# A change to a kernel

A Trainium2 kernel in raw Bass. Each change is traced through the code before it is run; then its result is given, and at the end why.

## The inputs

The reference program's inputs, by name, type and shape:

~~~text
x: float32 [2, 256, 128]
ctx_1024: float32 [2, 512, 128]
mask_1x1xSxS2_ik0: int32 [1, 1, 256, 512]
L0_attn_in_proj_weight: float32 [384, 128]
L0_attn_in_proj_bias: float32 [384]
L0_attn_rel_pos_keys: float32 [33, 128]
L0_attn_out_w: float32 [128, 128]
L0_attn_out_b: float32 [128]
L0_xattn_wq: float32 [128, 128]
L0_xattn_bq: float32 [128]
L0_xattn_wk: float32 [128, 128]
L0_xattn_bk: float32 [128]
L0_xattn_wv: float32 [128, 128]
L0_xattn_bv: float32 [128]
L0_xattn_wo: float32 [128, 128]
L0_xattn_bo: float32 [128]
L0_ffn_gate_w: float32 [128, 8]
L0_ffn_gate_b: float32 [8]
L0_ffn_w1: float32 [8, 128, 512]
L0_ffn_b1: float32 [8, 512]
L0_ffn_w2: float32 [8, 512, 128]
L0_ffn_b2: float32 [8, 128]
L0_ffn_ws1: float32 [128, 512]
L0_ffn_bs1: float32 [512]
L0_ffn_ws2: float32 [512, 128]
L0_ffn_bs2: float32 [128]
~~~

## The kernel

This version passes the check below. Parts that the changes do not touch are left out, as marked.

~~~python
from contextlib import ExitStack
import concourse.bass as bass
from concourse import mybir
F32 = mybir.dt.float32
F32R = mybir.dt.float32r
BF16 = mybir.dt.bfloat16
I32 = mybir.dt.int32
U32 = mybir.dt.uint32
ALU = mybir.AluOpType
ACT = mybir.ActivationFunctionType
AX = mybir.AxisListType
P = 128
B = 2
S = 256
SK = 512
H = 16
D = P // H
NT = B * S // P
QT = S // P
KT = SK // P
E = 8
EX = E + 1
HID = 512
HC = HID // P
GH = 4
NG = H // GH
QROWS = 32
KROWS = 2 + 3 * D
VROWS = 16
STEPS = B * NG
LN_EPS = 1e-5
HEAD_SCALE = float(D) ** -0.5
NEG = -1e9
# ... lines 34 to 39 stand in the diff
_at = 0
for _name, _n in (("in_b", 3 * P), ("rel", 3 * D), ("out_b", P), ("bq", P), ("bv", P), ("bo", P),
                  ("gate_b", E), ("iota", E), ("e", 4), ("minus_half", 4)):
    ROW[_name] = (_at, _at + _n)
    _at += _n
ROW_N = _at
COL = {}
_at = 0
for _name, _n in (("ident", P), ("out_w", P), ("wq", P), ("wo", P), ("gate_w", E), ("b1", EX * HC), ("bk", 1)):
# ... lines 49 to 55 stand in the diff
        def sem(name):
            return ctx.enter_context(nc.semaphore(name))
        def views(region, *shapes):
            out, at = [], 0
            for shape in shapes:
                n = 1
                for k in shape:
                    n *= k
                v = region[:, at:at + n]
                names = "abcd"[:len(shape)]
                if len(shape) > 1:
                    v = v.rearrange(f"p ({' '.join(names)}) -> p {' '.join(names)}", **dict(zip(names, shape)))
                out.append(v)
                at += n
            assert at <= region.shape[1]
            return out
        region_p = sb("region_p", [P, 2 * GH * KT * S])
        region_m = sb("region_m", [P, QT * SK + B * PROJ_W])
        region_n = sb("region_n", [P, QT * SK])
        region_x = sb("region_x", [P, B * S + PROJ_W])
        region_j = sb("region_j", [P, 4 * SK // 2])
# ... lines 77 to 86 left out
        b2r = sb("b2r", [EX, P])
        msk, bias_qkkv = views(region_m, (QT, SK), (B, PROJ_W))
        msk = msk.bitcast(I32)
        w1s = sb("w1s", [P, EX, HID])
        w2s = sb("w2s", [P, EX, HC, P])
# ... lines 92 to 95 left out
        ident = cl("ident")
# ... lines 97 to 106 left out
        res = sb("res", [P, NT, P])
        stats = sb("stats", [P, NT, 6])
        mv = sb("mv", [P, NT, 2])
        vare = sb("vare", [P, NT])
        rstd = sb("rstd", [P, NT])
# ... lines 112 to 123 left out
        kx = sb("kx", [P, NG, GH, B * SK], F32R)
        vx = sb("vx", [P, B * KT, H, VROWS])
        qf = sb("qf", [P, NT, P])
        qx = sb("qx", [P, NT, H, QROWS])
        qx_t = sb("qx_t", [P, NG, NT * P], F32R)
        qm_t = sb("qm_t", [P, 2, S], F32R)
# ... lines 130 to 135 left out
        x2, x2_t = views(region_n, (NT, P), (B, S))
        logit = sb("logit", [P, NT, E])
        top = sb("top", [P, NT, 8])
        topi = sb("topi", [P, NT, 8], U32)
        topf = sb("topf", [P, NT, 2])
        gap = sb("gap", [P, NT])
        e2 = sb("e2", [P, NT])
        den = sb("den", [P, NT])
# ... lines 144 to 155 stand in the diff
        in_x, in_mask, in_w1, in_w2, in_b2 = sem("in_x"), sem("in_mask"), sem("in_w1"), sem("in_w2"), sem("in_b2")
        ones_ready, in_ones, heads_done, kx_rows, out_done = sem("ones_ready"), sem("in_ones"), sem("heads_done"), sem("kx_rows"), sem("out_done")
# ... lines 158 to 165 stand in the diff
        kt_ready, kt_taken = sem("kt_ready"), sem("kt_taken")
        v_ready, v_taken = sem("v_ready"), sem("v_taken")
        kx_zero_v, kx_zero_g, kx_zero_a, vx_pad = sem("kx_zero_v"), sem("kx_zero_g"), sem("kx_zero_a"), sem("vx_pad")
        kl_ready, identb_ready = sem("kl_ready"), sem("identb_ready")
        mbias_ready, mt_ready, mt_taken = sem("mbias_ready"), sem("mt_ready"), sem("mt_taken")
        qx_ready, qxt_ready, qxt_taken = sem("qx_ready"), sem("qxt_ready"), sem("qxt_taken")
        turn_full, turn_free = sem("turn_full"), sem("turn_free")
        s_ready, max_done, negmax_ready = sem("s_ready"), sem("max_done"), sem("negmax_ready")
        st_ready, exp_done = sem("st_ready"), sem("exp_done")
        pv_ready, pv_taken, pv_zero = sem("pv_ready"), sem("pv_taken"), sem("pv_zero")
        x2_ready, comb_ready = sem("x2_ready"), sem("comb_ready")
        gap_ready, e2_ready = sem("gap_ready"), sem("e2_ready")
        up_ready, gelu_done, down_done, acc_done = sem("up_ready"), sem("gelu_done"), sem("down_done"), sem("acc_done")
        fin_ready = sem("fin_ready")
        warm_ready = sem("warm_ready")
        v_chain, g_chain = sem("v_chain"), sem("g_chain")
        inside = {(0, 2): "att_t1", (1, 0): "out_w1", (1, 3): "x1_t1", (2, 0): "q1", (2, 2): "qt2", (2, 3): "qt3",
                  (3, 0): "o0", (6, 0): "att2_t0", (6, 1): "wo0", (7, 0): "x2_t0", (7, 1): "gate0", (7, 3): "o6"}
        for i in range(3, STEPS):
            inside[i, 2] = f"o{i - 2}"
        turns = ["att_t0", "out_w0", "x1_t0", "q0", "qm0"]
        for i in range(STEPS):
# ... lines 188 to 199 stand in the diff
        @block.sync
        def _(sp):
            sp.dma_start(xw[:, :], x_t_w).then_inc(in_xw, 16)
            sp.dma_start(cw[:, :], ctx_w).then_inc(in_cw, 16)
            sp.dma_start(col[:, :], cols).then_inc(in_col, 16)
            sp.dma_start(xtok[:, :, :], x_tok).then_inc(in_x, 16)
            sp.dma_start(msk[:, :, :], mask).then_inc(in_mask, 16)
            sp.wait_ge(ones_ready, 1)
            sp.wait_ge(kx_zero_v, 1)
            sp.wait_ge(kx_zero_a, 1)
            sp.wait_ge(kx_zero_g, 1)
            for g in range(GH):
                sp.dma_start(kx[32 * g:32 * g + 2, :, g, :].bitcast(F32),
                             ones[0:2, :].unsqueeze(1).broadcast_to([2, NG, B * SK])).then_inc(in_ones, 16)
            parts = heads.rearrange("h d j n -> (h d) j n")
            sp.wait_ge(kt_taken, 4)
            for j in (0, 2):
                sp.dma_start(parts[:, j, :], kh_[:, :]).then_inc(heads_done, 16)
            sp.wait_ge(kl_ready, 1)
            sp.dma_start(parts[:, 1, :], kl_[:, :]).then_inc(heads_done, 16)
            sp.wait_ge(heads_done, 16 * 3)
            for g in range(GH):
                sp.dma_start(kx[32 * g + 2:32 * g + KROWS, :, g, :].bitcast(F32),
                             heads.rearrange("(a g) d j n -> g (d j) a n", g=GH)[g]).then_inc(kx_rows, 16)
            sp.dma_start(w1s[:, :, :], w1).then_inc(in_w1, 16)
# ... lines 225 to 230 stand in the diff
            sp.wait_ge(out_done, 16 * B)
        @block.gpsimd
        def _(pool):
            pool.memset(ones[0:2, :], 1.0).then_inc(ones_ready, 1)
            pool.memset(kx[:, 2:4, :, :].bitcast(F32), 0.0).then_inc(kx_zero_g, 1)
            pool.wait_ge(in_row, 16)
            pool.wait_ge(in_x, 16)
            pool.tensor_tensor(xb[:, :, :], xtok[:, :, :], rw("out_b").unsqueeze(1).broadcast_to([P, NT, P]),
                               ALU.add).then_inc(xb_ready, 1)
# ... lines 240 to 242 left out
            pool.tensor_tensor(kl[:, :], kf[:, :], kh[:, :].bitcast(F32), ALU.subtract).then_inc(kl_ready, 1)
            pool.memset(qx[:, :, :, 0:2], 0.0).then_inc(qx_pad, 1)
            pool.memset(qx[:, :, :, 2 + 3 * D:QROWS], 0.0).then_inc(qx_pad, 1)
            pool.memset(vx[:, :, :, D:D + 1], 1.0).then_inc(vx_pad, 1)
            pool.memset(vx[:, :, :, D + 1:VROWS], 0.0).then_inc(vx_pad, 1)
            pool.memset(comb[:, :, E:EX], 1.0).then_inc(vx_pad, 1)
            def inv_sqrt(k, t0):
                pool.wait_ge(var_ready, k)
                pool.tensor_tensor(rstd[:, t0:t0 + 2], vare[:, t0:t0 + 2], rw("minus_half")[:, 0:2], ALU.pow)\
                    .then_inc(rstd_ready, 1)
            def router_exp(b):
# ... lines 254 to 277 stand in the diff
            act.dma_start(row[:, :], rows).then_inc(in_row, 16)
            act.wait_ge(kx_zero_v, 1)
            act.activation(kx[:, 1, :, :], kx[:, 0, :, :].bitcast(F32), ACT.Copy).then_inc(kx_zero_a, 1)
            act.wait_ge(in_col, 16)
            for b in range(B):
                act.wait_ge(kt_ready, b + 1)
                act.activation(kf[:, b * SK:(b + 1) * SK], bank[4 + b][:, :], ACT.Identity, bias=cl("bk"))\
                    .then_inc(kt_taken, 1)
                act.activation(kh[:, b * SK:(b + 1) * SK], bank[4 + b][:, :], ACT.Identity, bias=cl("bk"))\
                    .then_inc(kt_taken, 1)
            def self_exp(t):
                act.wait_ge(sd_ready, t + 1)
                act.activation(se[:, t, :, :], sd[:, t, :, :], ACT.Exp, scale=HEAD_SCALE).then_inc(se_ready, 1)
# ... lines 291 to 300 stand in the diff
                act.wait_ge(pv_ready, i + 1)
                act.activation(ot[:, i % 2, :], bank[6][:, 0:S], ACT.Copy).then_inc(pv_taken, 1)
            self_exp(0)
            take("att_t0", att_t[:, 0:S], turn[:, 0:S])
            for half in range(2):
                act.wait_ge(mt_ready, half + 1)
                act.activation(mbias_t[:, 2 * half:2 * half + 2, :].rearrange("p k q -> p (k q)"),
                               bank[1 + 2 * half][:, :], ACT.Copy).then_inc(mt_taken, 1)
# ... lines 309 to 315 left out
            for i in range(STEPS):
                for g in range(GH):
                    n = GH * i + g
                    act.wait_ge(st_ready, n + 1)
                    if i >= 2:
                        act.wait_ge(pv_ready, i - 1)
# ... lines 322 to 328 left out
                    if what == "att_t1":
                        take(what, att_t[:, S:2 * S], turn[:, 0:S])
                    if what == "x1_t1":
                        take(what, x1_t[:, S:2 * S], turn[:, 0:S])
                    if what in ("qt2", "qt3"):
                        pair = int(what[2]) - 2
                        take(what, qx_t[:, 2 * pair:2 * pair + 2, S:2 * S],
                             turn[:, :].rearrange("p (a q) -> p a q", a=2))
                    if what == "att2_t0":
# ... lines 338 to 369 stand in the diff
                if turn_no[what]:
                    pe.wait_ge(turn_free, turn_no[what])
            pe.wait_ge(warm_ready, 1)
            for k in range(WARM):
                pe.matmul(turn[:, 0:P], ident_b[:, :], ident_b[:, :], start=True, stop=True)
# ... lines 375 to 385 left out
            for b in range(B):
                if b == 1:
                    pe.wait_ge(qkv_taken, 1)
                for k in range(KT):
                    mm = pe.matmul(bank[6 * (1 - b)][:, k * P:(k + 1) * P],
# ... lines 391 to 393 left out
            def masks_t():
                pe.wait_ge(mbias_ready, QT)
                pe.wait_ge(qkv_taken, NT)
                for half in range(2):
                    for k in range(2):
                        for q in range(QT):
                            kt = 2 * half + k
                            mm = pe.transpose(bank[1 + 2 * half][:, (k * QT + q) * P:(k * QT + q + 1) * P],
                                              mbias[:, q, kt * P:(kt + 1) * P], ident)
                    mm.then_inc(mt_ready, 1)
            def turn_tiles(what, src, b):
                turn_begin(what)
                for q in range(QT):
                    mm = pe.transpose(turn[:, q * P:(q + 1) * P], src[:, 2 * b + q, :], ident)
                mm.then_inc(turn_full, 1)
            def turn_product(what, lhs, rhs, n):
                turn_begin(what)
                for q in range(QT):
                    mm = pe.matmul(turn[:, q * P:q * P + n], lhs[:, q * P:(q + 1) * P], rhs, start=True, stop=True)
                mm.then_inc(turn_full, 1)
            def parts_t(dst, b, pair, done):
                for a2 in range(2):
                    for q in range(QT):
                        a = 2 * pair + a2
                        mm = pe.transpose(dst[:, (a2 * QT + q) * P:(a2 * QT + q + 1) * P],
                                          qx[:, 2 * b + q, GH * a:GH * a + GH, :], ident)
                mm.then_inc(done, 1)
            def issue(what):
                b = int(what[-1])
                if what.startswith("att_t"):
                    pe.wait_ge(att_ready, b + 1)
                    turn_tiles(what, att, b)
                elif what.startswith("out_w"):
                    pe.wait_ge(turn_free, full(f"att_t{b}"))
                    turn_product(what, att_t[:, b * S:(b + 1) * S], cl("out_w"), P)
                elif what.startswith("x1_t"):
                    pe.wait_ge(x1_ready, b + 1)
                    turn_tiles(what, x1, b)
                elif what.startswith("qt"):
                    pe.wait_ge(qx_ready, 2)
                    turn_begin(what)
                    parts_t(turn, 1, b - 2, turn_full)
                elif what.startswith("q"):
                    pe.wait_ge(turn_free, full(f"x1_t{b}"))
                    turn_product(what, x1_t[:, b * S:(b + 1) * S], cl("wq"), P)
                elif what.startswith("o"):
                    turn_out(b)
                elif what.startswith("att2_t"):
                    pe.wait_ge(turn_free, full(f"o{NG * (b + 1) - 1}"))
                    turn_tiles(what, att2, b)
                elif what.startswith("wo"):
                    pe.wait_ge(turn_free, full(f"att2_t{b}"))
                    turn_product(what, att2_t[:, :], cl("wo"), P)
                elif what.startswith("x2_t"):
                    pe.wait_ge(x2_ready, b + 1)
                    turn_tiles(what, x2, b)
                elif what.startswith("gate"):
                    pe.wait_ge(turn_free, full(f"x2_t{b}"))
                    turn_product(what, x2_t[:, b, :], cl("gate_w"), E)
# ... lines 453 to 479 left out
            def turn_negmax(i):
# ... lines 481 to 483 left out
                for q in range(QT):
                    mm = pe.transpose(turn[:, q * P:(q + 1) * P], qx[:, 2 * b + q, GH * a:GH * a + GH, :], ident)
                mm.then_inc(turn_full, 1)
            def scores_t(i, g):
# ... lines 488 to 493 left out
                for j in range(2):
# ... lines 495 to 497 left out
                    for k in range(2):
                        at = b * SK + (2 * j + k) * P
                        mm = pe.matmul(bank[pair + j][:, k * S:(k + 1) * S], kx[:, a, g, at:at + P],
                                       qm_t[:, i % 2, :], start=False, stop=(k == 1), skip_group_check=True)
                mm.then_inc(st_ready, 1)
            def values(i):
                b, a = i // NG, i % NG
                pe.wait_ge(exp_done, 2 * GH * (i + 1))
                if i == 0:
                    pe.wait_ge(v_taken, 2)
                    pe.wait_ge(vx_pad, 3)
                    pe.wait_ge(pv_zero, 1)
                if i >= 1:
                    pe.wait_ge(pv_taken, i)
                for k in range(KT):
                    for g in range(GH):
                        mm = pe.matmul(bank[6][32 * g:32 * g + VROWS, 0:S], vx[:, b * KT + k, GH * a + g, :],
                                       pt[:, (GH * i + g) % (2 * GH), k * S:(k + 1) * S],
                                       start=(k == 0), stop=(k == KT - 1))
                mm.then_inc(pv_ready, 1)
            def turn_out(i):
                pe.wait_ge(pv_taken, i + 1)
                turn_begin(f"o{i}")
                for q in range(QT):
                    mm = pe.transpose(turn[:, q * P:(q + 1) * P], ot[:, i % 2, q * P:(q + 1) * P], ident)
# ... lines 523 to 534 left out
            for i in range(STEPS):
                for g in range(GH):
                    if i + 1 < STEPS:
                        if i + 1 == NG and g == 0:
                            pe.wait_ge(turn_free, full("qt3"))
                        scores(i + 1, g)
                    scores_t(i, g)
                    if (i, g) in inside:
                        issue(inside[i, g])
                    if (i, g) == (STEPS - 1, 1):
                        values(i - 1)
                if 1 <= i < STEPS - 1:
                    values(i - 1)
# ... lines 548 to 575 stand in the diff
                turn_begin(f"comb_t{b}")
                for q in range(QT):
                    mm = pe.transpose(turn[0:EX, q * P:(q + 1) * P], comb[:, 2 * b + q, :], ident)
# ... lines 579 to 613 stand in the diff
            def link(ins):
                chain[0] += 1
                ins.then_inc(v_chain, 1)
                dve.wait_ge(v_chain, chain[0])
            def note(ins):
                chain[0] += 1
                ins.then_inc(v_chain, 1)
                return chain[0]
            dve.memset(ident_b[:, :], 0.0).then_inc(warm_ready, 1)
            dve.memset(kx[:, 0, :, :].bitcast(F32), 0.0).then_inc(kx_zero_v, 1)
            dve.wait_ge(in_row, 16)
            in_b, rel = rw("in_b"), rw("rel").rearrange("p (r d) -> p r d", r=3)
            for s in range(B):
                dve.tensor_copy(bias_qkkv[:, s, 0:P], in_b[:, 0:P]).then_inc(v_chain, 1)
                dve.tensor_copy(bias_qkkv[:, s, 3 * P:4 * P], in_b[:, 2 * P:3 * P]).then_inc(v_chain, 1)
# ... lines 629 to 663 left out
            def self_values(t):
# ... lines 665 to 672 left out
                dve.tensor_tensor(att[:, 2 * t:2 * t + 2, :].rearrange("p q n -> p (q n)"),
                                  prod[:, t, 0, :], prod[:, t, 1, :], ALU.add).then_inc(att_ready, 1)
# ... lines 675 to 680 left out
            dve.tensor_scalar(qsc[:, :], any_[:, :], HEAD_SCALE, None, ALU.mult).then_inc(v_chain, 1)
            dve.tensor_scalar(big[:, :], any_[:, :], NEG, None, ALU.mult).then_inc(v_chain, 1)
            chain[0] += 2
            dve.wait_ge(v_chain, chain[0])
            for q in range(QT):
                dve.tensor_scalar(mbias[:, q, :], gone[:, q, :], big[:, q:q + 1], None, ALU.mult)\
                    .then_inc(mbias_ready, 1)
            def context_values(b):
                dve.wait_ge(v_ready, b + 1)
                dve.tensor_tensor(vx[:, b * KT:(b + 1) * KT, :, 0:D],
# ... lines 691 to 699 stand in the diff
                    dve.bn_aggr(mv[:, 2 * b + q, :], stats[:, 2 * b + q, :]).then_inc(v_chain, 1)
                chain[0] += 2
# ... lines 702 to 712 stand in the diff
                        chain[0] += 1
                ins.then_inc(done, 1)
            def residual(b):
                dve.wait_ge(turn_full, full(f"out_w{b}"))
                dve.wait_ge(xb_ready, 1)
                dve.tensor_tensor(res[:, 2 * b:2 * b + 2, :], turn[:, 0:S].rearrange("p (q n) -> p q n", q=QT),
                                  xb[:, 2 * b:2 * b + 2, :], ALU.add).then_inc(turn_free, 1)
            def split_q(b):
                dve.wait_ge(turn_full, full(f"q{b}"))
                for q in range(QT):
                    ins = dve.scalar_tensor_tensor(qf[:, 2 * b + q, :], turn[:, q * P:(q + 1) * P], qsc[:, q:q + 1],
                                                   bqs[:, q, :], ALU.mult, ALU.add)
                    if q == 0:
                        ins.then_inc(v_chain, 1)
                        chain[0] += 1
                        dve.wait_ge(v_chain, chain[0])
                ins.then_inc(turn_free, 1)
                dve.wait_ge(turn_free, full(f"q{b}"))
# ... lines 731 to 762 left out
            def neg_max(i):
# ... lines 764 to 773 left out
                for q in range(QT):
                    ins = dve.scalar_tensor_tensor(low[:, q].bitcast(F32R), m[:, q].unsqueeze(2), -1.0, high[:, q],
# ... lines 776 to 785 left out
            def take_out(i):
                b, a = i // NG, i % NG
                dve.wait_ge(turn_full, full(f"o{i}"))
                o = turn[:, 0:S].rearrange("p (q g r) -> p q g r", q=QT, g=GH)
                link(dve.reciprocal(orec[:, :, :].unsqueeze(3), o[:, :, :, D:D + 1]))
                dst = att2[:, 2 * b:2 * b + 2, a * GH * D:(a + 1) * GH * D].rearrange("p q (g d) -> p q g d", g=GH)
                dve.tensor_tensor(dst, o[:, :, :, 0:D], orec[:, :, :].unsqueeze(3).broadcast_to([P, QT, GH, D]),
                                  ALU.mult).then_inc(turn_free, 1)
            def after_attention(b):
                dve.wait_ge(turn_full, full(f"wo{b}"))
                dve.wait_ge(x1b_ready, 1)
                dve.tensor_tensor(res[:, 2 * b:2 * b + 2, :], turn[:, 0:S].rearrange("p (q n) -> p q n", q=QT),
                                  x1b[:, 2 * b:2 * b + 2, :], ALU.add).then_inc(turn_free, 1)
                dve.wait_ge(turn_free, full(f"wo{b}"))
                norm(3 + b, b, x2, x2_ready)
            def x2_low(b):
                dve.wait_ge(x2t_ready, b + 1)
                dve.wait_ge(turn_free, full(f"x2_t{b}"))
                dve.tensor_tensor(x2l[:, b, :], x2_t[:, b, :], x2h[:, b, :].bitcast(F32), ALU.subtract)\
                    .then_inc(x2l_ready, 1)
            def router(b):
                two = slice(2 * b, 2 * b + 2)
                dve.wait_ge(turn_full, full(f"gate{b}"))
                dve.tensor_tensor(logit[:, two, :], turn[:, 0:S].rearrange("p (q n) -> p q n", q=QT)[:, :, 0:E],
                                  rw("gate_b").unsqueeze(1).broadcast_to([P, QT, E]), ALU.add).then_inc(turn_free, 1)
                dve.wait_ge(turn_free, full(f"gate{b}"))
                for t in range(2 * b, 2 * b + 2):
                    link(dve.max(top[:, t, :], logit[:, t, :]))
                    link(dve.max_index(topi[:, t, :], top[:, t, :], logit[:, t, :]))
                dve.tensor_copy(topf[:, two, :], topi[:, two, 0:2]).then_inc(v_chain, 1)
                chain[0] += 1
                dve.tensor_tensor(gap[:, two], top[:, two, 1], top[:, two, 0], ALU.subtract).then_inc(gap_ready, 1)
            def router_end(b):
                two = slice(2 * b, 2 * b + 2)
                dve.wait_ge(e2_ready, b + 1)
                link(dve.tensor_scalar(den[:, two], e2[:, two], 1.0, None, ALU.add))
                link(dve.reciprocal(gw[:, two, 0], den[:, two]))
                link(dve.tensor_tensor(gw[:, two, 1], e2[:, two], gw[:, two, 0], ALU.mult))
                for t in range(2 * b, 2 * b + 2):
                    link(dve.tensor_scalar(hot[:, t, :], rw("iota"), topf[:, t, 0:1], gw[:, t, 0:1],
                                           ALU.is_equal, ALU.mult))
                    link(dve.tensor_scalar(comb[:, t, 0:E], rw("iota"), topf[:, t, 1:2], gw[:, t, 1:2],
                                           ALU.is_equal, ALU.mult))
                    ins = dve.tensor_tensor(comb[:, t, 0:E], comb[:, t, 0:E], hot[:, t, :], ALU.add)
                    if t == 2 * b:
# ... lines 831 to 854 stand in the diff
            neg_max(0)
            take_negmax(0)
            for i in range(STEPS):
                for g in range(GH):
                    if i + 1 < STEPS:
                        row_max(i + 1, g)
                    what = inside.get((i, g - 1), "")
                    if (i, g) == (1, 0):
                        context_values(0)
                        dve.wait_ge(v_taken, 2)
                        dve.memset(bank[6][:, 0:S], 0.0).then_inc(pv_zero, 1)
                    if what == "out_w1":
                        residual(1)
                        dve.wait_ge(turn_free, full("out_w1"))
# ... lines 869 to 877 left out
                    if (i, g) == (7, 0):
                        norm_end(3, 0, x2, x2_ready)
                    if what == "gate0":
                        x2_low(0)
                        router(0)
                        router_end(0)
                if i + 1 < STEPS:
# ... lines 885 to 911 stand in the diff
    import concourse.bacc as bacc
    from concourse.bass_utils import run_bass_kernel_spmd
    def a(name):
        return np.asarray(inputs[name])
    x, c = a("x"), a("ctx_1024")
    w = a("L0_attn_in_proj_weight").T
    arrays = {
# ... lines 919 to 932 left out
        "w2": np.concatenate([a("L0_ffn_w2"), a("L0_ffn_ws2")[None]], axis=0)
              .reshape(EX, HC, P, P).transpose(2, 0, 1, 3),
    }
    arrays = {k: np.ascontiguousarray(v) for k, v in arrays.items()}
    nc = bacc.Bacc("TRN2", target_bir_lowering=False, num_devices=1)
    aps = {k: nc.dram_tensor(k, v.shape, mybir.dt.from_np(v.dtype), kind="ExternalInput").ap()
           for k, v in arrays.items()}
# ... lines 940 to 945 stand in the diff
~~~

## The check

Each version is built for the chip and then run in the instruction-level simulator with its race detector on. The run must end, and the outputs must be finite and agree with the reference within bounds. A version can fail by a data race, a semaphore race, a deadlock, NaN or inf, wrong values, a read of memory that it has not written, or a refusal by the build. The simulator fills memory that was never written with NaN and refuses most reads of bytes that still belong to an earlier tile. The race detector takes semaphore waits and drains, with what follows from them, as order. Queue order serves between TensorE's matmuls and transposes, except in the row-tile case below; on another engine it does not order a compute instruction's write after an earlier compute instruction's read, whatever the distance. It also counts as data races, when nothing orders them, two engines on one PSUM bank and 32-partition quadrant, reads included; two matmuls from different row tiles of one tiling mode into one bank and quadrant; and two Pool instructions in which different Q7 cores both read or both write the same 16 partitions, the cores being counted from each operand's start partition. A wait on an engine's compute instruction covers its earlier compute instructions. Most reads of SBUF or PSUM bytes last written under another tensor's name are refused, padding included.

## Change 1, to the kernel above

~~~diff
--- before.py
+++ after.py
@@ -34,6 +34,8 @@
 LOWEST = -3.0e38
 WARM = 32
 KEEP = (8, 2, 3, 4, 2, 6, 3, 2, 6)
+SPLIT_FROM = 4
+IN_STEPS = 15
 REL = 16
 PROJ_W = 4 * P
 ROW = {}
@@ -49,7 +51,7 @@
     COL[_name] = (_at, _at + _n)
     _at += _n
 COL_N = _at
-def decoder_layer(nc, x_t_w, x_tok, ctx_w, cols, rows, b2_rows, mask, w1, w2, heads, out):
+def decoder_layer(nc, x_t_w, x_tok, ctx_w, cols, rows, b2_rows, mask, w1, w2, heads, weights, out):
     with ExitStack() as ctx:
         def sb(name, shape, dt=F32):
             return ctx.enter_context(nc.sbuf_tensor(name, shape, dt))
@@ -144,12 +146,21 @@
         gw = sb("gw", [P, NT, 2])
         hot = sb("hot", [P, NT, E])
         comb = sb("comb", [P, NT, EX])
-        hs, acc, fin = views(region_m, (4, S), (NT, P), (NT, P))
-        kx_flat = kx[:, :, :, :].rearrange("p a g n -> p (a g n)")
-        w1h = [kx_flat[:, 2 * HID * e:2 * HID * e + HID] for e in range(EX)]
-        w1l = [kx_flat[:, 2 * HID * e + HID:2 * HID * (e + 1)] for e in range(EX)]
-        x2h, x2l = [kx_flat[:, 2 * HID * EX + B * S * k:2 * HID * EX + B * S * (k + 1)]
-                    .rearrange("p (b n) -> p b n", b=B) for k in range(2)]
+        hs, acc, fin = views(region_m, (4, S), (B, S), (NT, P))
+        spare = sb("spare", [P, HID], F32R)
+        qx_flat = qx_t[:, :, :].rearrange("p a n -> p (a n)")
+        x2h, x2l = [qx_flat[:, B * S * k:B * S * (k + 1)].rearrange("p (b n) -> p b n", b=B) for k in range(2)]
+        [tmp] = views(region_j, (S,))
+        h_high, h_low = [qx[:, 2 * k:2 * k + 2, :, :].bitcast(F32R).rearrange("p t h r -> p (t h r)")
+                         .rearrange("p (u n) -> p u n", u=4) for k in range(2)]
+        chunk = [kx[:, a, g, 0:HID] for a in range(NG) for g in range(GH)]
+        chunk += [kx[:, a, g, SK:SK + HID] for a in range(NG - 1) for g in range(GH)]
+        chunk += [qx_flat[:, (2 + k) * HID:(3 + k) * HID] for k in range(2)]
+        chunk += [kx[:, NG - 1, g, SK:SK + HID] for g in range(GH)]
+        chunk += [qm_t[:, :, :].rearrange("p k n -> p (k n)"), spare[:, :]]
+        order = [E] + list(range(E))
+        w_high, w_low = chunk[0::2], chunk[1::2]
+        cb = pt[:, 0:4, :].rearrange("p s n -> p (s n)").rearrange("p (b e n) -> p b e n", b=B, e=E)
         bank = [ctx.enter_context(nc.psum_tensor(f"bank{i}", [P, 512], F32)) for i in range(8)]
         turn = bank[7]
         in_row, in_xw, in_cw, in_col = sem("in_row"), sem("in_xw"), sem("in_cw"), sem("in_col")
@@ -158,8 +169,11 @@
         qkv_ready, qkv_taken = sem("qkv_ready"), sem("qkv_taken")
         sd_ready, se_ready = sem("sd_ready"), sem("se_ready")
         gone_ready, qx_pad = sem("gone_ready"), sem("qx_pad")
-        w1h_ready, w1l_ready, x2t_ready, x2l_ready = (
-            sem("w1h_ready"), sem("w1l_ready"), sem("x2t_ready"), sem("x2l_ready"))
+        wh_ready, wl_ready, x2t_ready, x2l_ready = (
+            sem("wh_ready"), sem("wl_ready"), sem("x2t_ready"), sem("x2l_ready"))
+        comb_stored, cb_ready = sem("comb_stored"), sem("cb_ready")
+        high_by_v, high_by_a, low_by_v, low_by_g = sem("high_by_v"), sem("high_by_a"), sem("low_by_v"), sem("low_by_g")
+        mul_done = sem("mul_done")
         att_ready = sem("att_ready")
         var_ready, rstd_ready = sem("var_ready"), sem("rstd_ready")
         x1_ready, xb_ready, x1b_ready = sem("x1_ready"), sem("xb_ready"), sem("x1b_ready")
@@ -188,12 +202,15 @@
             turns += [inside[i, g] for g in range(GH) if (i, g) in inside]
             if i + 1 < STEPS:
                 turns.append(f"qm{i + 1}")
-        turns += ["o7", "comb_t0", "b20", "att2_t1", "wo1", "x2_t1", "gate1", "comb_t1", "b21"]
+        later = {1: "o7", 3: "att2_t1", 6: "wo1", 8: "b20", 10: "x2_t1", 13: "gate1", 18: "comb_t1",
+                 38: "fin0", 44: "b21"}
+        turns += ["comb_t0"] + [later[u] for u in sorted(later)] + ["fin1"]
+        taken = {u + 4: what for u, what in later.items()}
         turn_no = {what: k for k, what in enumerate(turns)}
         def full(what):
             return turn_no[what] + 1
         UNITS = B * EX * HC
-        AHEAD = 3
+        AHEAD = 4
         block = ctx.enter_context(nc.Block())
         def score_bank(n):
             return bank[(0, 1, 4, 5)[n % 4]] if n < 2 * GH else bank[n % 2]
@@ -225,6 +242,15 @@
             sp.dma_start(b2r[:, :], b2_rows).then_inc(in_b2, 16)
             sp.dma_start(w2s[:, :, :, :], w2).then_inc(in_w2, 16)
             for b in range(B):
+                sp.wait_ge(turn_free, full(f"comb_t{b}"))
+                sp.dma_start(weights[b], comb_t[0:E, 0:S]).then_inc(comb_stored, 16)
+                sp.wait_ge(comb_stored, 16 * (b + 1))
+                sp.wait_ge(pv_ready, STEPS - 1)
+                for e in range(0, E, 2):
+                    sp.dma_start(cb[:, b, e:e + 2, :].rearrange("p e n -> p (e n)"),
+                                 weights[b, e:e + 2, :].rearrange("e n -> (e n)").unsqueeze(0)
+                                 .broadcast_to([P, 2 * S])).then_inc(cb_ready, 16)
+            for b in range(B):
                 sp.wait_ge(fin_ready, b + 1)
                 sp.dma_start(out[b].rearrange("(t p) d -> p t d", p=P), fin[:, 2 * b:2 * b + 2, :])\
                     .then_inc(out_done, 16)
@@ -254,24 +280,37 @@
                 pool.wait_ge(gap_ready, b + 1)
                 pool.tensor_tensor(e2[:, 2 * b:2 * b + 2], rw("e")[:, 0:2], gap[:, 2 * b:2 * b + 2], ALU.pow)\
                     .then_inc(e2_ready, 1)
-            def w1_low(e):
-                pool.wait_ge(w1h_ready, e + 1)
-                pool.tensor_tensor(w1l[e], w1s[:, e, :], w1h[e].bitcast(F32), ALU.subtract).then_inc(w1l_ready, 1)
+            def weights_low(m):
+                pool.wait_ge(wh_ready, m + 1)
+                src = w1s[:, order[m // 2], :] if m % 2 == 0 else \
+                    w2s[:, order[m // 2], :, :].rearrange("p c n -> p (c n)")
+                pool.tensor_tensor(w_low[m], src, w_high[m].bitcast(F32), ALU.subtract).then_inc(wl_ready, 1)
             inv_sqrt(1, 0)
             inv_sqrt(2, 2)
             pool.wait_ge(x1_ready, 2)
             pool.tensor_tensor(x1b[:, :, :], x1[:, :, :], rw("bo").unsqueeze(1).broadcast_to([P, NT, P]),
                                ALU.add).then_inc(x1b_ready, 1)
-            for e in range(0, 4):
-                w1_low(e)
-            inv_sqrt(3, 0)
-            for e in range(4, 8):
-                w1_low(e)
-            router_exp(0)
-            w1_low(8)
-            inv_sqrt(4, 2)
-            router_exp(1)
-            inv_sqrt(5, 0)
+            for m in range(IN_STEPS):
+                weights_low(m)
+                if m == 10:
+                    inv_sqrt(3, 0)
+                if m == 13:
+                    router_exp(0)
+            for u in range(UNITS):
+                if u % 2 == 0:
+                    pool.wait_ge(high_by_v, u // 2 + 1)
+                    if u >= 4:
+                        pool.wait_ge(down_done, u - 3)
+                    pool.tensor_tensor(h_low[:, u % 4, :], hs[:, u % 4, :], h_high[:, u % 4, :].bitcast(F32),
+                                       ALU.subtract).then_inc(low_by_g, 1)
+                if u == 11:
+                    inv_sqrt(4, 2)
+                if u in (13, 14, 15):
+                    weights_low(2 + u)
+                if u == 17:
+                    router_exp(1)
+                if u == 43:
+                    inv_sqrt(5, 0)
             inv_sqrt(6, 2)
         @block.scalar
         def _(act):
@@ -291,10 +330,19 @@
             def take(what, dst, src):
                 act.wait_ge(turn_full, full(what))
                 act.activation(dst, src, ACT.Copy).then_inc(turn_free, 1)
+            def weights_high(m):
+                src = w1s[:, order[m // 2], :] if m % 2 == 0 else \
+                    w2s[:, order[m // 2], :, :].rearrange("p c n -> p (c n)")
+                act.activation(w_high[m], src, ACT.Copy).then_inc(wh_ready, 1)
             def take_x2(b):
                 act.wait_ge(turn_full, full(f"x2_t{b}"))
                 act.activation(x2_t[:, b, :], turn[:, 0:S], ACT.Copy).then_inc(x2t_ready, 1)
                 act.activation(x2h[:, b, :], turn[:, 0:S], ACT.Copy).then_inc(turn_free, 1)
+            def unit_high(u):
+                act.wait_ge(gelu_done, u + 1)
+                if u >= 4:
+                    act.wait_ge(down_done, u - 3)
+                act.activation(h_high[:, u % 4, :], hs[:, u % 4, :], ACT.Copy).then_inc(high_by_a, 1)
             def take_values(i):
                 if i >= 2:
                     act.wait_ge(turn_full, full(f"o{i - 2}"))
@@ -338,32 +386,39 @@
                         take(what, att2_t[:, :], turn[:, 0:S])
                     if what == "x2_t0":
                         take_x2(0)
-                    e = GH * (i - 5) + g
-                    if e == 0:
+                    m = GH * (i - SPLIT_FROM) + g
+                    if m == 0:
                         act.wait_ge(in_w1, 16)
-                    if 0 <= e < EX:
-                        act.wait_ge(st_ready, GH * (5 + e // GH))
-                        act.activation(w1h[e], w1s[:, e, :], ACT.Copy).then_inc(w1h_ready, 1)
+                        act.wait_ge(in_w2, 16)
+                    if 0 <= m < IN_STEPS:
+                        weights_high(m)
                     if (i, g) == (STEPS - 1, 2):
                         take_values(STEPS - 2)
             for u in range(UNITS):
-                b, e, hc = u // (EX * HC), u // HC % EX, u % HC
+                e, hc = order[u // HC % EX], u % HC
                 act.wait_ge(up_ready, u + 1)
                 if u >= 4:
-                    act.wait_ge(down_done, u - 3)
+                    act.wait_ge(low_by_v if u % 2 else low_by_g, (u - 4) // 2 + 1)
                 act.activation(hs[:, u % 4, :], bank[u % 4][:, 0:S], ACT.Gelu,
                                bias=col[:, COL["b1"][0] + e * HC + hc:COL["b1"][0] + e * HC + hc + 1])\
                     .then_inc(gelu_done, 1)
+                if u % 2 == 0 and u:
+                    unit_high(u - 1)
+                if u == 0:
+                    take("comb_t0", comb_t[0:EX, :], turn[0:EX, 0:S])
                 if u == 1:
                     take_values(STEPS - 1)
-                if u == 4:
-                    take("comb_t0", comb_t[0:EX, :], turn[0:EX, 0:S])
-                if u == 8:
-                    take("att2_t1", att2_t[:, :], turn[:, 0:S])
-                if u == 16:
+                what = taken.get(u)
+                if what == "att2_t1":
+                    take(what, att2_t[:, :], turn[:, 0:S])
+                if what == "x2_t1":
                     take_x2(1)
-                if u == 26:
-                    take("comb_t1", comb_t[0:EX, :], turn[0:EX, 0:S])
+                if what == "comb_t1":
+                    act.wait_ge(comb_stored, 16)
+                    take(what, comb_t[0:EX, :], turn[0:EX, 0:S])
+                if u in (11, 12, 13):
+                    weights_high(4 + u)
+            unit_high(UNITS - 1)
         @block.tensor
         def _(pe):
             def turn_begin(what):
@@ -548,28 +603,34 @@
                 if i + 1 < STEPS:
                     turn_negmax(i + 1)
             def up(u):
-                b, e, hc = u // (EX * HC), u // HC % EX, u % HC
+                b, o, hc = u // (EX * HC), u // HC % EX, u % HC
                 if u >= 4:
                     pe.wait_ge(gelu_done, u - 3)
                 if hc == 0 and b == 0:
-                    pe.wait_ge(w1l_ready, e + 1)
+                    pe.wait_ge(wl_ready, 2 * o + 1)
                 if u % (EX * HC) == 0:
                     pe.wait_ge(turn_free, full(f"x2_t{b}"))
                     pe.wait_ge(x2l_ready, b + 1)
-                for k, (w, v) in enumerate(((w1h, x2h), (w1h, x2l), (w1l, x2h))):
-                    mm = pe.matmul(bank[u % 4][:, 0:S], w[e][:, hc * P:(hc + 1) * P], v[:, b, :],
-                                   start=(k == 0), stop=(k == 2))
+                w = slice(hc * P, (hc + 1) * P)
+                for k, (lhs, rhs) in enumerate(((w_high, x2h), (w_high, x2l), (w_low, x2h))):
+                    mm = pe.matmul(bank[u % 4][:, 0:S], lhs[2 * o][:, w], rhs[:, b, :], start=(k == 0), stop=(k == 2))
                 mm.then_inc(up_ready, 1)
             def down(u):
-                b, e, hc = u // (EX * HC), u // HC % EX, u % HC
-                o = u // HC
-                pe.wait_ge(gelu_done, u + 1)
-                if hc == 0 and o >= 2:
-                    pe.wait_ge(acc_done, o - 1)
-                for q in range(QT):
-                    mm = pe.matmul(bank[4 + o % 2][:, q * P:(q + 1) * P], hs[:, u % 4, q * P:(q + 1) * P],
-                                   w2s[:, e, hc, :], start=(hc == 0 and q == 0), stop=(hc == HC - 1),
-                                   skip_group_check=True)
+                b, o, hc = u // (EX * HC), u // HC % EX, u % HC
+                n = u // HC
+                if hc == 0 and b == 0:
+                    pe.wait_ge(wl_ready, 2 * o + 2)
+                if hc == 0 and n >= 3:
+                    pe.wait_ge(mul_done, n - 2)
+                if n == 2 and hc == 0:
+                    pe.wait_ge(pv_taken, STEPS)
+                pe.wait_ge(high_by_a if u % 2 else high_by_v, u // 2 + 1)
+                w = slice(hc * P, (hc + 1) * P)
+                for k, (lhs, rhs) in enumerate(((w_high, h_high), (w_low, h_high), (w_high, h_low))):
+                    if k == 2:
+                        pe.wait_ge(low_by_v if u % 2 else low_by_g, u // 2 + 1)
+                    mm = pe.matmul(bank[4 + n % 3][:, 0:S], lhs[2 * o + 1][:, w], rhs[:, u % 4, :],
+                                   start=(hc == 0 and k == 0), stop=(hc == HC - 1 and k == 2))
                 mm.then_inc(down_done, 1)
             def turn_comb(b):
                 pe.wait_ge(comb_ready, b + 1)
@@ -579,35 +640,36 @@
                 mm.then_inc(turn_full, 1)
             def turn_b2(b):
                 pe.wait_ge(turn_free, full(f"comb_t{b}"))
-                turn_product(f"b2{b}", comb_t[0:EX, :], b2r[:, :], P)
+                turn_begin(f"b2{b}")
+                pe.matmul(turn[:, 0:S], b2r[:, :], comb_t[0:EX, :], start=True, stop=True).then_inc(turn_full, 1)
+            def turn_fin(b):
+                pe.wait_ge(acc_done, (EX + 1) * (b + 1))
+                turn_begin(f"fin{b}")
+                for q in range(QT):
+                    mm = pe.transpose(turn[:, q * P:(q + 1) * P], acc[:, b, q * P:(q + 1) * P], ident)
+                mm.then_inc(turn_full, 1)
             pe.wait_ge(max_done, 2 * GH * STEPS)
-            for u in range(AHEAD):
-                up(u)
+            pe.wait_ge(in_b2, 16)
+            up(0)
+            up(1)
+            turn_comb(0)
             values(STEPS - 1)
-            pe.wait_ge(in_w2, 16)
-            pe.wait_ge(in_b2, 16)
+            up(2)
+            up(3)
             for u in range(UNITS):
+                down(u)
+                what = later.get(u, "")
+                if what.startswith("comb_t"):
+                    turn_comb(1)
+                elif what.startswith("b2"):
+                    turn_b2(int(what[-1]))
+                elif what.startswith("fin"):
+                    turn_fin(0)
+                elif what:
+                    issue(what)
                 if u + AHEAD < UNITS:
                     up(u + AHEAD)
-                down(u)
-                if u == 1:
-                    issue("o7")
-                if u == 2:
-                    turn_comb(0)
-                if u == 4:
-                    turn_b2(0)
-                if u == 6:
-                    issue("att2_t1")
-                if u == 9:
-                    issue("wo1")
-                if u == 14:
-                    issue("x2_t1")
-                if u == 17:
-                    issue("gate1")
-                if u == 24:
-                    turn_comb(1)
-                if u == 27:
-                    turn_b2(1)
+            turn_fin(1)
         @block.vector
         def _(dve):
             chain = [0]
@@ -691,9 +753,9 @@
                                   bank[6 * (1 - b)][:, :].rearrange("p (k h d) -> p k h d", k=KT, h=H),
                                   rw("bv").rearrange("p (h d) -> p h d", h=H).unsqueeze(1)
                                   .broadcast_to([P, KT, H, D]), ALU.add).then_inc(v_taken, 1)
-            def norm(k, b, dst, done):
-                for q in range(QT):
-                    dve.bn_stats(stats[:, 2 * b + q, :], res[:, 2 * b + q, :]).then_inc(v_chain, 1)
+            def norm(k, b, dst, done, src=None):
+                for q in range(QT):
+                    dve.bn_stats(stats[:, 2 * b + q, :], src[:, q, :] if src is not None else res[:, 2 * b + q, :]).then_inc(v_chain, 1)
                 chain[0] += 2
                 dve.wait_ge(v_chain, chain[0])
                 for q in range(QT):
@@ -702,11 +764,11 @@
                 dve.wait_ge(v_chain, chain[0])
                 dve.tensor_scalar(vare[:, 2 * b:2 * b + 2], mv[:, 2 * b:2 * b + 2, 1], LN_EPS, None, ALU.add)\
                     .then_inc(var_ready, 1)
-            def norm_end(k, b, dst, done):
+            def norm_end(k, b, dst, done, src=None):
                 dve.wait_ge(rstd_ready, k)
                 for q in range(QT):
                     t = 2 * b + q
-                    ins = dve.tensor_scalar(dst[:, t, :], res[:, t, :], mv[:, t, 0:1], rstd[:, t:t + 1],
+                    ins = dve.tensor_scalar(dst[:, t, :], src[:, q, :] if src is not None else res[:, t, :], mv[:, t, 0:1], rstd[:, t:t + 1],
                                             ALU.subtract, ALU.mult)
                     if q == 0:
                         ins.then_inc(v_chain, 1)
@@ -831,24 +893,51 @@
                         link(ins)
                 ins.then_inc(comb_ready, 1)
                 dve.wait_ge(comb_ready, b + 1)
-            def acc_init(b):
+            def acc_bias(b):
                 dve.wait_ge(turn_full, full(f"b2{b}"))
-                dve.tensor_tensor(acc[:, 2 * b:2 * b + 2, :], turn[:, 0:S].rearrange("p (q n) -> p q n", q=QT),
-                                  x2[:, 2 * b:2 * b + 2, :], ALU.add).then_inc(turn_free, 1)
+                dve.wait_ge(acc_done, acc_no[0])
+                dve.tensor_tensor(acc[:, b, :], turn[:, 0:S], acc[:, b, :], ALU.add).then_inc(turn_free, 1)
                 dve.wait_ge(turn_free, full(f"b2{b}"))
-            def accumulate(o):
-                b, e = o // EX, o % EX
-                if o:
-                    dve.wait_ge(acc_done, o)
-                dve.wait_ge(down_done, HC * (o + 1))
-                dst = res if e == EX - 1 else acc
-                for q in range(QT):
-                    t = 2 * b + q
-                    ins = dve.scalar_tensor_tensor(dst[:, t, :], bank[4 + o % 2][:, q * P:(q + 1) * P],
-                                                   comb[:, t, e:e + 1], acc[:, t, :], ALU.mult, ALU.add)
-                    if q == 0:
-                        link(ins)
-                ins.then_inc(acc_done, 1)
+                dve.engine_nop().then_inc(acc_done, 1)
+                acc_no[0] += 1
+            acc_no = [0]
+            def accumulate(n):
+                b, o = n // EX, n % EX
+                dve.wait_ge(down_done, HC * (n + 1))
+                src = bank[4 + n % 3][:, 0:S]
+                if o == 0:
+                    dve.tensor_tensor(acc[:, b, :], src, x2_t[:, b, :], ALU.add).then_inc(mul_done, 1)
+                else:
+                    if o % 2:
+                        dve.wait_ge(cb_ready, 16 * (E // 2 * b + (o + 1) // 2))
+                    if acc_no[0]:
+                        dve.wait_ge(acc_done, acc_no[0])
+                    dve.tensor_tensor(tmp[:, :], src, cb[:, b, order[o], :], ALU.mult).then_inc(mul_done, 1)
+            def accumulate_end(n):
+                b, o = n // EX, n % EX
+                dve.wait_ge(mul_done, n + 1)
+                if o == 0:
+                    return
+                dve.wait_ge(acc_done, acc_no[0])
+                dve.tensor_tensor(acc[:, b, :], tmp[:, :], acc[:, b, :], ALU.add).then_inc(acc_done, 1)
+                acc_no[0] += 1
+            def unit_parts(u):
+                if u >= 4:
+                    dve.wait_ge(down_done, u - 3)
+                if u % 2 == 0:
+                    dve.wait_ge(gelu_done, u + 1)
+                    dve.tensor_copy(h_high[:, u % 4, :], hs[:, u % 4, :]).then_inc(high_by_v, 1)
+                else:
+                    dve.wait_ge(high_by_a, u // 2 + 1)
+                    dve.tensor_tensor(h_low[:, u % 4, :], hs[:, u % 4, :], h_high[:, u % 4, :].bitcast(F32),
+                                      ALU.subtract).then_inc(low_by_v, 1)
+            def last_norm(b):
+                dve.wait_ge(turn_full, full(f"fin{b}"))
+                norm(5 + b, b, fin, fin_ready, turn[:, 0:S].rearrange("p (q n) -> p q n", q=QT))
+            def last_norm_end(b):
+                norm_end(5 + b, b, fin, fin_ready, turn[:, 0:S].rearrange("p (q n) -> p q n", q=QT))
+                dve.wait_ge(fin_ready, b + 1)
+                dve.engine_nop().then_inc(turn_free, 1)
             dve.wait_ge(mbias_ready, QT)
             for g in range(GH):
                 row_max(0, g)
@@ -885,27 +974,35 @@
                     neg_max(i + 1)
                     take_negmax(i + 1)
             take_out(6)
-            take_out(7)
-            acc_init(0)
-            accumulate(0)
-            after_attention(1)
-            accumulate(1)
-            norm_end(4, 1, x2, x2_ready)
-            accumulate(2)
-            accumulate(3)
-            x2_low(1)
-            router(1)
-            router_end(1)
-            accumulate(4)
-            accumulate(5)
-            acc_init(1)
-            for o in range(6, B * EX):
-                accumulate(o)
-                if o == EX - 1 or o == 2 * EX - 1:
-                    b = o // EX
-                    dve.wait_ge(acc_done, o + 1)
-                    norm(5 + b, b, fin, fin_ready)
-                    norm_end(5 + b, b, fin, fin_ready)
+            for u in range(UNITS):
+                unit_parts(u)
+                what = taken.get(u)
+                if what == "o7":
+                    take_out(7)
+                if what == "wo1":
+                    after_attention(1)
+                if u == 12:
+                    norm_end(4, 1, x2, x2_ready)
+                if what in ("b20", "b21"):
+                    acc_bias(int(what[-1]))
+                if what == "gate1":
+                    x2_low(1)
+                    router(1)
+                if u == 19:
+                    router_end(1)
+                if what == "fin0":
+                    last_norm(0)
+                if u == 44:
+                    last_norm_end(0)
+                if u % HC == 3 and u >= 7:
+                    accumulate(u // HC - 1)
+                if u % HC == 0 and u >= 8:
+                    accumulate_end(u // HC - 2)
+            accumulate_end(B * EX - 2)
+            accumulate(B * EX - 1)
+            accumulate_end(B * EX - 1)
+            last_norm(1)
+            last_norm_end(1)
 _OUT = ((B, S, P), "float32")
 def kernel(**inputs):
     import numpy as np
@@ -940,6 +1037,7 @@
     aps["rows"] = aps["rows"].broadcast_to([P, ROW_N])
     y = nc.dram_tensor("y", _OUT[0], F32, kind="ExternalOutput").ap()
     heads = nc.dram_tensor("heads", (H, D, 3, B * SK), F32, kind="Internal").ap()
-    decoder_layer(nc, *aps.values(), heads, y)
+    weights = nc.dram_tensor("weights", (B, E, S), F32, kind="Internal").ap()
+    decoder_layer(nc, *aps.values(), heads, weights, y)
     r = run_bass_kernel_spmd(nc, [arrays], core_ids=[0])
     return r.results[0]["y"]
~~~

### Trace

1. The diff, in order.
 - Constants: `SPLIT_FROM = 4`, `IN_STEPS = 15`; new DRAM `weights`.
 - Views: `acc` becomes `(B, S)`; new `spare`, `tmp` (region_j), `h_high`/`h_low` (qx), `chunk` (kx, qx_t, qm_t, spare), `cb` (pt slots 0 to 3); `x2h`/`x2l` move to qx_t.
 - Semaphores: `wh_ready`, `wl_ready`, `comb_stored`, `cb_ready`, `high_by_*`, `low_by_*`, `mul_done`.
 - Turn order: `later`, `taken`, `fin0`, `fin1`; `AHEAD = 4`.
 - SP: stores `comb_t`, loads `cb` with four broadcasts per batch.
 - Pool: `weights_low`, even `h_low`.
 - ACT: `weights_high`, odd `h_high`, new take schedule.
 - PE: split-precision `up`/`down`, banks 4, 5, 6; `turn_b2` transposed; `turn_fin`.
 - DVE: `norm` with `src`, `acc_bias`, `accumulate`, `accumulate_end`, `unit_parts`, `last_norm`, and a new unit loop.
 - Host: the `weights` tensor and argument.

2. Sizes. `hs` 1024 + `acc` 512 + `fin` 512 = 2048, and region_m is 1024 + 1024 = 2048. `cb` needs 2·8·256 = 4096, and four pt slots of 1024 give 4096. `chunk` has 16 + 12 + 2 + 4 + 2 = 36 entries, so 18 high and 18 low, matching m = 0..17. `spare` adds 2 KiB per partition. The full SBUF total cannot be formed from the printed lines.

3. Are the kx chunks overwritten while attention still reads them? m = 0 comes at i = 4, g = 0, after `act.wait_ge(st_ready, n + 1)` with n = 16, so every batch 0 product is done. m = 0..7 takes the batch 0 halves. m = 8 at (6, 0) takes batch 1, a = 0, used in step 4. m = 12 at (7, 0) takes a = 2, used in step 6; st_ready 29 is past it. m = 14 at (7, 2) takes qx_t a = 2 and 3; `scores(7, g)` was issued during i = 6, ahead of scores_t(7, 2). m = 15..17 at u = 11..13 take kx a = 3, qm_t and spare, long after attention. `weights_low` waits `wh_ready` m + 1, and its writes are covered by the same PE progress. This closes.

4. x2h and x2l are qx_t a = 0 and 1, last read by scores of step 5; `x2_t0` is taken in step 7. Closed. h_high and h_low lie in qx, last read by `turn_negmax(7)` at the end of i = 6. DVE writes h_high after `gelu_done` 1, which follows up(0) on PE, which follows that transpose. Pool follows `high_by_v`. Closed.

5. The hs rotation. At u = 4 ACT waits low_by_g ≥ 1, meaning h_low(0) is done. That instruction reads hs slot 0 after DVE read it to produce h_high(0) and `high_by_v`. At u = 5 it waits low_by_v ≥ 1, from unit 1. ACT issues `unit_high(u - 1)` only at even u: unit 1 at u = 2, unit 3 at u = 4. ACT at u = 4 needs only unit 0's low part, and at u = 5 needs DVE's unit 1, which needs high_by_a 1 from u = 2. No cycle.

6. Startup. PE runs up(0), up(1), turn_comb(0), values(7), up(2), up(3). DVE has finished `router_end(0)` before the new loop, giving comb_ready 1. ACT takes comb_t0 at u = 0 and take_values(7) at u = 1. values(7) waits for `exp_done` 64, so score banks 2 to 5 are drained before up(2) and down(0). Bank 6 is first used by down(8), after `pe.wait_ge(pv_taken, STEPS)`. Closed.

7. Down banks. n = 3 reuses bank 4 and waits mul_done ≥ 1, given by accumulate(0) at DVE u = 7; down(12) is PE's position. DVE reaching u = 7 needs gelu and high parts up to 7, with down_done 4. No cycle. Orientation: lhsT is w2 [hid, dout], rhs is [hid, token], so the result is [dout, token], matching `x2_t`, `cb` and the new b2 product.

8. cb. SP waits pv_ready ≥ 7, so values(6), the last reader of pt slots 0 to 3, is done. Four DMAs then go out with no wait between, each `.then_inc(cb_ready, 16)`, while DVE at n = 1 waits only for 16, at n = 3 for 32. Can another DMA's increments meet the wait for 16? The Trainium skill's page "DMA: Bandwidth & Descriptors" says that two DMAs in flight on one semaphore can fill each other's counts, and that completion is not FIFO per issuing engine. So the first wait can pass before e = 0, 1 has landed: a possible semaphore race. Whether the detector treats one queue's DMAs as ordered is not shown.

9. Turn order. PE issues comb_t0, o7 at 1, att2_t1 at 3, wo1 at 6, b20 at 8, x2_t1 at 10, gate1 at 13, comb_t1 at 18, fin0 at 38, b21 at 44, fin1, the same order as `turns`. Takers act at u + 4. comb_t is overwritten only after comb_stored 16 and after b20 is freed. Closed.

10. acc_done. Its increments:
 - `accumulate_end`: `dve.tensor_tensor(acc[:, b, :], tmp[:, :], acc[:, b, :], ALU.add).then_inc(acc_done, 1)`, but only past `if o == 0: return`.
 - `acc_bias`: `dve.engine_nop().then_inc(acc_done, 1)`.
 accumulate with o = 0 increments `mul_done` only.
 Batch 0 by hand: u = 8 gives accumulate_end(0), which returns. u = 12 gives acc_bias(0), count 1, then accumulate_end(1), count 2. u = 16 gives n = 2, count 3. u = 40 gives n = 8, count 9.
 So batch 0 yields 8 + 1 = 9 increments.

11. The consumer: `pe.wait_ge(acc_done, (EX + 1) * (b + 1))` in turn_fin. EX = E + 1 = 9, so fin0 waits for 10. Can a tenth come from elsewhere before it? u = 44 gives accumulate_end(9), o = 0, which returns. The next increments are at u = 48: acc_bias(1) and accumulate_end(10). But DVE at u = 42 runs last_norm(0), which does `dve.wait_ge(turn_full, full("fin0"))`, supplied only by the transposes behind PE's wait. PE stands at u = 38 for acc_done 10; DVE stands at u = 42 for turn_full of fin0.

12. Can DVE reach u = 42 at all? up(38 + 4) is issued after turn_fin(0), so PE has issued up only to 41. unit_parts(42) waits `gelu_done` 43, needing up(42), so DVE in fact stops there, one line sooner. accumulate_end(8) at u = 40 is reached: up(40) was issued at PE u = 36. The count stays at 9 either way. Could an omitted line increment acc_done? DVE's own waits use acc_no, raised only with the two increments above, and the old `dve.wait_ge(acc_done, o)` matched a count starting at zero, so no unseen increment fits. fin1 has the same mismatch: it waits for 20 where the total is 18.

13. Remaining places. `last_norm` reads turn from one PSUM input per instruction, and the engine_nop frees the turn after the fin_ready wait. tmp's other users in region_j are left out. Neither alters the count.

14. Ranking. The stall at fin0 is arithmetic, 9 increments against a wait for 10, and holds on every schedule. The cb_ready wait of step 8 executes earlier but depends on how DMA completions on one queue are ordered. The forecast is a hang: PE in `turn_fin(0)`, with ACT, DVE and Pool behind it for up(42).

Verdict before the run: it deadlocks (chance of passing: 3 in 100).

### Result

The version failed with a semaphore race.

~~~text
SemaphoreRace: DVE (I-2807) waits for semaphore $125 cb_ready >= 16, which can be met by SP (I-82) (incremented it to 16) and also by SP (I-85) (incremented it to 64): on hardware the wait may pass after either.
~~~

## Trying a fix

Step 8 found it: the wait for 16 on cb_ready can be met by SP's I-82, and also by I-85, the fourth unwaited broadcast. A wait after each broadcast orders them. The short count of steps 10 to 12 stands behind it and is mended too.

~~~diff
--- before.py
+++ after.py
@@ -251,4 +251,5 @@
                                  weights[b, e:e + 2, :].rearrange("e n -> (e n)").unsqueeze(0)
                                  .broadcast_to([P, 2 * S])).then_inc(cb_ready, 16)
+                    sp.wait_ge(cb_ready, 16 * (E // 2 * b + e // 2 + 1))
             for b in range(B):
                 sp.wait_ge(fin_ready, b + 1)
@@ -644,5 +645,5 @@
                 pe.matmul(turn[:, 0:S], b2r[:, :], comb_t[0:EX, :], start=True, stop=True).then_inc(turn_full, 1)
             def turn_fin(b):
-                pe.wait_ge(acc_done, (EX + 1) * (b + 1))
+                pe.wait_ge(acc_done, EX * (b + 1))
                 turn_begin(f"fin{b}")
                 for q in range(QT):
~~~

SP issues each broadcast only after the previous count is complete, so every later increment follows those a DVE wait counted. With 9 and 18, `turn_fin` waits for the last sum of each batch; the ninth comes at u = 40, whose `up(40)` PE issued at u = 36. SP now waits on nothing but its own transfers there. The remaining risk is the left-out users of `region_j`, the space total and numerical bounds. Chance of passing: 83 in 100.

The patched version passed the check.

The run confirms that the `cb_ready` waits are accepted and that counts 9 and 18 let both `turn_fin` calls go on; the patched version was not run on a chip. The patch cures both faults. It gives up the overlap of a batch's four broadcasts; one semaphore per pair, with reuse held back, would be another place to mend the race.

## Why change 1 failed

The deciding rule is how a wait for at least a count treats increments beyond it: one is safe if ordered after the wait, or after the increments that the wait counted. The Trainium skill's DMA page supplies the hardware side: completion is not FIFO per issuing engine. Before the change, DVE read the expert weights straight from `comb`, with no DMA between, and the three DMAs on `heads_done` were waited for as a full total.

The second fault has a rule of its own: a wait's target must be reachable from increments that do not depend on that wait. The bias adds one per batch, but the first product adds none, so a batch gives EX.

A chip would be exposed to the race too: DVE could multiply by stale bytes of `pt`. The page records stale reads of this kind on trn2; this kernel was not run there.

The trace in hindsight. Step 8 found the race, then left it open with "Whether the detector treats one queue's DMAs as ordered is not shown". The check counts waits and drains as order, the page cited in that step denies FIFO completion, and neither a wait nor a drain stands between the four DMAs. Step 14 then put the hang first because it is certain, although it admitted that the `cb_ready` wait executes earlier: DVE meets it at u = 11. A detector needs only the missing order, not an unlucky schedule.

Steps 10 and 11 count the second fault rightly, but that hang was not run, since the race came first. Steps 11 and 12 put DVE's stop one unit late. `unit_parts(41)` waits for `high_by_a` 21, which comes from `unit_high(41)`; ACT issues that at u = 42, after its wait for `up(42)`. So DVE would stop at u = 41, still with 9 increments made.

To carry over. When several DMAs in flight increment one semaphore, accept only a wait for the full total of all issued, or order each DMA after the earlier waits or after the increments that they count, or give each DMA its own semaphore with any reuse ordered in the same way. Rank such a missing order by where its wait executes, ahead of a later certain hang.
